# Packing the pair products into 31 columns per sample instead of 32, with matching hidden, score, gram and mask shapes

A Trainium2 kernel in raw Bass, reviewed for correctness before it was run.

## The reference

~~~python
import numpy as np
import jax
import jax.numpy as jnp
def _softmax(x, axis=-1):
    return jax.nn.softmax(x, axis=axis)
def _gelu(x):
    return jax.nn.gelu(x, approximate=True)
def _silu(x):
    return jax.nn.silu(x)
def _sigmoid(x):
    return jax.nn.sigmoid(x)
def _layernorm(x, axis=-1, eps=1e-05):
    m = jnp.mean(x, axis=axis, keepdims=True)
    v = jnp.var(x, axis=axis, keepdims=True)
    return (x - m) / jnp.sqrt(v + eps)
def _scatter_add(tgt, idx, src, axis=0):
    return tgt.at[idx].add(src)
def _segment_sum(src, seg, n):
    return jax.ops.segment_sum(src, seg, n)
kernel_name = 'mk_rec_standalone_d1_rec_r8_4e0ca1'
def setup_inputs(seed: int=0):
    np.random.seed(seed)
    _w = jnp.asarray
    def _rec_inputs():
        import jax
        import jax.numpy as jnp
        _rk = jax.random.key(seed)
        r_x = jnp.stack([jax.random.randint(jax.random.fold_in(jax.random.fold_in(_rk, 1), 0), (2048,), 72, 99964, jnp.int32), jax.random.randint(jax.random.fold_in(jax.random.fold_in(_rk, 1), 1), (2048,), 78, 99917, jnp.int32), jax.random.randint(jax.random.fold_in(jax.random.fold_in(_rk, 1), 2), (2048,), 131, 99898, jnp.int32), jax.random.randint(jax.random.fold_in(jax.random.fold_in(_rk, 1), 3), (2048,), 78, 99862, jnp.int32), jax.random.randint(jax.random.fold_in(jax.random.fold_in(_rk, 1), 4), (2048,), 17, 99945, jnp.int32), jax.random.randint(jax.random.fold_in(jax.random.fold_in(_rk, 1), 5), (2048,), 152, 99949, jnp.int32), jax.random.randint(jax.random.fold_in(jax.random.fold_in(_rk, 1), 6), (2048,), 81, 99775, jnp.int32), jax.random.randint(jax.random.fold_in(jax.random.fold_in(_rk, 1), 7), (2048,), 79, 99885, jnp.int32), jax.random.randint(jax.random.fold_in(jax.random.fold_in(_rk, 1), 8), (2048,), 71, 99987, jnp.int32), jax.random.randint(jax.random.fold_in(jax.random.fold_in(_rk, 1), 9), (2048,), 29, 99954, jnp.int32), jax.random.randint(jax.random.fold_in(jax.random.fold_in(_rk, 1), 10), (2048,), 28, 99945, jnp.int32), jax.random.randint(jax.random.fold_in(jax.random.fold_in(_rk, 1), 11), (2048,), 55, 99939, jnp.int32), jax.random.randint(jax.random.fold_in(jax.random.fold_in(_rk, 1), 12), (2048,), 18, 99907, jnp.int32), jax.random.randint(jax.random.fold_in(jax.random.fold_in(_rk, 1), 13), (2048,), 3, 99946, jnp.int32), jax.random.randint(jax.random.fold_in(jax.random.fold_in(_rk, 1), 14), (2048,), 6, 99946, jnp.int32), jax.random.randint(jax.random.fold_in(jax.random.fold_in(_rk, 1), 15), (2048,), 190, 99935, jnp.int32), jax.random.randint(jax.random.fold_in(jax.random.fold_in(_rk, 1), 16), (2048,), 96, 99865, jnp.int32), jax.random.randint(jax.random.fold_in(jax.random.fold_in(_rk, 1), 17), (2048,), 20, 99964, jnp.int32), jax.random.randint(jax.random.fold_in(jax.random.fold_in(_rk, 1), 18), (2048,), 45, 99917, jnp.int32), jax.random.randint(jax.random.fold_in(jax.random.fold_in(_rk, 1), 19), (2048,), 32, 99942, jnp.int32), jax.random.randint(jax.random.fold_in(jax.random.fold_in(_rk, 1), 20), (2048,), 1, 99938, jnp.int32), jax.random.randint(jax.random.fold_in(jax.random.fold_in(_rk, 1), 21), (2048,), 5, 99978, jnp.int32), jax.random.randint(jax.random.fold_in(jax.random.fold_in(_rk, 1), 22), (2048,), 1, 12483, jnp.int32), jax.random.randint(jax.random.fold_in(jax.random.fold_in(_rk, 1), 23), (2048,), 131, 99973, jnp.int32), jax.random.randint(jax.random.fold_in(jax.random.fold_in(_rk, 1), 24), (2048,), 46, 99986, jnp.int32), jax.random.randint(jax.random.fold_in(jax.random.fold_in(_rk, 1), 25), (2048,), 11, 12488, jnp.int32), jax.random.randint(jax.random.fold_in(jax.random.fold_in(_rk, 1), 26), (2048,), 22, 99973, jnp.int32), jax.random.randint(jax.random.fold_in(jax.random.fold_in(_rk, 1), 27), (2048,), 33, 99714, jnp.int32), jax.random.randint(jax.random.fold_in(jax.random.fold_in(_rk, 1), 28), (2048,), 39, 99987, jnp.int32), jax.random.randint(jax.random.fold_in(jax.random.fold_in(_rk, 1), 29), (2048,), 97, 99990, jnp.int32), jax.random.randint(jax.random.fold_in(jax.random.fold_in(_rk, 1), 30), (2048,), 15, 99971, jnp.int32), jax.random.randint(jax.random.fold_in(jax.random.fold_in(_rk, 1), 31), (2048,), 14, 99990, jnp.int32)], axis=0)
        return r_x
    r_x = _rec_inputs()
    def _L0_rec_setup():
        import jax, jax.numpy as jnp
        import numpy as np
        F = 32
        B = 256
        K = 64
        H = 64
        VOCAB = 12500
        key = jax.random.key(seed)
        ks = jax.random.split(key, 7)
        x = jax.random.randint(ks[0], (F, B), 0, VOCAB)
        emb_v = jax.random.normal(ks[1], (VOCAB, K), jnp.float32) * 0.05
        at_w = jax.random.normal(ks[2], (K, H), jnp.float32) * 0.1
        at_b = jnp.zeros((H,), jnp.float32)
        at_h = jax.random.normal(ks[3], (H, 1), jnp.float32) * 0.1
        p = jax.random.normal(ks[4], (K, 1), jnp.float32) * 0.1
        w0 = jnp.zeros((), jnp.float32)
        w1 = jax.random.normal(ks[5], (VOCAB, 1), jnp.float32) * 0.05
        return {'x': x, 'emb_v': emb_v, 'at_w': at_w, 'at_b': at_b, 'at_h': at_h, 'p': p, 'w0': w0, 'w1': w1}
    _L0_rec_all = _L0_rec_setup()
    _L0_rec_in = {k: v for k, v in _L0_rec_all.items() if k in ('emb_v', 'at_w', 'at_b', 'at_h', 'p', 'w0', 'w1')}
    del _L0_rec_all
    return {'r_x': r_x, 'L0_rec_emb_v': _L0_rec_in['emb_v'], 'L0_rec_at_w': _L0_rec_in['at_w'], 'L0_rec_at_b': _L0_rec_in['at_b'], 'L0_rec_at_h': _L0_rec_in['at_h'], 'L0_rec_p': _L0_rec_in['p'], 'L0_rec_w0': _L0_rec_in['w0'], 'L0_rec_w1': _L0_rec_in['w1']}
def reference(r_x, L0_rec_emb_v, L0_rec_at_w, L0_rec_at_b, L0_rec_at_h, L0_rec_p, L0_rec_w0, L0_rec_w1):
    import jax
    import jax.numpy as jnp
    def _L0_rec_ref(x, emb_v, at_w, at_b, at_h, p, w0, w1):
        import jax, jax.numpy as jnp
        import numpy as np
        F = 32
        B = 256
        K = 64
        H = 64
        VOCAB = 12500
        V = emb_v[x]
        iu, ju = np.triu_indices(F, k=1)
        VV = V[iu] * V[ju]
        hid = jax.nn.relu(jnp.einsum('pbk,kh->pbh', VV, at_w) + at_b)
        score = jnp.einsum('pbh,ho->pbo', hid, at_h)
        pooled = jnp.sum(VV * score, axis=0)
        at_fm_score = pooled @ p
        fm1 = w0 + jnp.sum(w1[x], axis=0)
        logit = at_fm_score + fm1
        prob = jax.nn.sigmoid(logit)
        return prob
    y = _L0_rec_ref(r_x, L0_rec_emb_v, L0_rec_at_w, L0_rec_at_b, L0_rec_at_h, L0_rec_p, L0_rec_w0, L0_rec_w1)
    return y
_drawn_inputs = setup_inputs
def setup_inputs(seed=0):
    import zlib
    import numpy as np
    out = dict(_drawn_inputs(seed))
    spreads = {'L0_rec_at_b': (0.0, 0.8)}
    factors = {'L0_rec_emb_v': 5.784,
     'L0_rec_at_w': 8.0,
     'L0_rec_at_h': 8.0,
     'L0_rec_p': 7.795,
     'L0_rec_w1': 7.883}
    for name, (base, spread) in spreads.items():
        noise = np.random.default_rng([zlib.crc32(name.encode()), seed]).standard_normal(out[name].shape)
        drawn = base * np.exp(spread * noise) if base else spread * noise
        out[name] = jnp.asarray(drawn.astype(out[name].dtype))
    for name, factor in factors.items():
        out[name] = (out[name] * factor).astype(out[name].dtype)
    return out
~~~

## The kernel before

This version passed the check below.

~~~python
import itertools
from contextlib import ExitStack
import concourse.bass as bass
from concourse import mybir
FIELDS, BATCH, EMB, HID, VOCAB = 32, 2048, 64, 64, 12500
QUARTERS = 4
NB = BATCH // QUARTERS
NM = NB // QUARTERS
FILL_M = 4
FILLS = NM // FILL_M
GROUP = FILL_M * QUARTERS
TILES = 2 * FILL_M
GATHERS = 2 * TILES
STEPS = FIELDS // 4
ROUNDS = 2 * STEPS
COLS = GROUP * FIELDS
ORDER = [(s, g) for s in range(STEPS) for g in range(2)]
FIRST_ORDER = [(s, g) for g in range(2) for s in range(STEPS // 2)] + ORDER[ROUNDS // 2:]
TURN_BEFORE, LATE_TURN = 6, 12
LATE_FILLS = (1, 2)
LOOP_BEFORE = 2
SCORED_AFTER = {5: (-1, (6, 7)), 11: (0, (0, 1, 2)), 15: (0, (3, 4, 5))}
LAST_STEPS = (6, 7)
X_SLOTS, H_SLOTS, Z_SLOTS = 4, 8, 3
RAW_SLOT = 5
HALF_FIELDS = FIELDS // 2
ROW = EMB + 1
EMB_AT, W1_AT = (1, 0), (0, EMB)
JOINT = EMB + 2
RUN = VOCAB // 128 // 4 * 4
PIECES = 4
PIECE = RUN // PIECES
MAIN = 128 * RUN
TAIL_RUN = 4
PLAIN_FILLS = 1
TAIL = (VOCAB - MAIN) // TAIL_RUN
GROUP_AFTER = (0, 3, 7, 10)
LANES, IN_FLIGHT, HELD_FILLS = 4, 3, 4
def segments(s):
    low = 2 * s + 1
    return [(2 * s, low, FIELDS, 0), (HALF_FIELDS + 2 * s, 0, low, HALF_FIELDS)]
def turn_before(t):
    return LATE_TURN if isinstance(t, int) and t in LATE_FILLS else TURN_BEFORE
def z_slot(t, r):
    return (r if r < turn_before(t) else r + 1) % Z_SLOTS
TURN_SLOT = TURN_BEFORE % Z_SLOTS
def z_before(t, r):
    if r == 2:
        return -3
    if r < 2:
        return r - 2
    return r - 2 if turn_before(t) <= r < turn_before(t) + 2 else r - 3
def afm_kernel(nc, r_x, emb_v, at_w, at_b, at_h, p, w0, w1, out):
    fp32, bf16 = mybir.dt.float32, mybir.dt.bfloat16
    int32, uint32 = mybir.dt.int32, mybir.dt.uint32
    ALU = mybir.AluOpType
    ACT = mybir.ActivationFunctionType
    AX = mybir.AxisListType
    table = nc.dram_tensor("table", (VOCAB, JOINT), fp32, kind="Internal").ap()
    ctx = ExitStack()
    with ctx:
        def sb(name, shape, dt=fp32):
            return ctx.enter_context(nc.sbuf_tensor(name, shape, dt))
        def ps(name, shape):
            return ctx.enter_context(nc.psum_tensor(name, shape, fp32))
        def sem(name):
            return ctx.enter_context(nc.semaphore(name))
        w_sb = sb("w_sb", [128, HID])
        bias = sb("bias", [128, 1])
        hcol = sb("hcol", [128, 1])
        pcol = sb("pcol", [128, 1])
        pmask = sb("pmask", [128, 2])
        w0_sb = sb("w0_sb", [QUARTERS, 1])
        ident = sb("ident", [128, 128])
        score_w = sb("score_w", [128, STEPS, FIELDS])
        zeros = sb("zeros", [128, COLS], bf16)
        upper = sb("upper", [128, FIELDS])
        jrow_i = sb("jrow_i", [128, FIELDS], int32)
        prow_i = sb("prow_i", [128, 1], int32)
        step_i = sb("step_i", [128, STEPS, FIELDS // STEPS, STEPS], int32)
        own_step = sb("own_step", [128, STEPS, FIELDS])
        bits_i = sb("bits_i", [128, 4], int32)
        row_i = sb("row_i", [128, 1])
        row_q = sb("row_q", [128, 1])
        first_half = sb("first_half", [128, 1])
        upper_first = sb("upper_first", [128, FIELDS])
        lower_last = sb("lower_last", [128, HALF_FIELDS])
        pick_Q = sb("pick_Q", [128, QUARTERS])
        pick = sb("pick", [128, 2 * QUARTERS - 1])
        idx_raw = sb("idx_raw", [128, NB], int32)
        idx = sb("idx", [128, NB], uint32)
        joint_idx = sb("joint_idx", [128, NB], uint32)
        raw_w1 = sb("raw_w1", [128, RUN])
        joined = sb("joined", [128, RUN, JOINT])
        tail = sb("tail", [TAIL, TAIL_RUN, JOINT])
        tail_w1 = sb("tail_w1", [TAIL, TAIL_RUN])
        rows = [sb(f"rows{i}", [128, TILES, 2, ROW]) for i in range(2)]
        V = [sb(f"V{i}", [128, 2 * GROUP, FIELDS]) for i in range(2)]
        pV = sb("pV", [128, 2 * GROUP, 2, 2, FIELDS // 2])
        X = sb("X", [128, X_SLOTS, 2, 2 * COLS])
        H = sb("H", [128, H_SLOTS, 2, 2 * COLS])
        raw = H[:, RAW_SLOT:H_SLOTS, :, :].rearrange("p s h c -> p (s h c)").rearrange("p (r e) -> p r e", e=EMB)
        gram = [sb(f"gram{i}", [128, GROUP, FIELDS]) for i in range(2)]
        gram_last = sb("gram_last", [128, GROUP, HALF_FIELDS])
        prod = sb("prod", [128, GROUP, FIELDS])
        idx_wrap, idx_sum = [z[:, :, :].rearrange("p b j -> p (b j)") for z in (gram[0], prod)]
        part = sb("part", [128, FILLS * GROUP])
        w1_all = sb("w1_all", [128, QUARTERS, NM])
        y_sb = sb("y_sb", [QUARTERS, QUARTERS, NM])
        warm = sb("warm", [QUARTERS, 1])
        Z = ps("Z", [128, Z_SLOTS, 2, COLS])
        SG = [ps(f"SG{i}", [128, GROUP, FIELDS]) for i in range(2)]
        logit = Z[0:QUARTERS, 0:2, :, 0:NM].rearrange("a s h m -> a (s h) m")
        idx_loaded = sem("idx_loaded")
        idx_chain = sem("idx_chain")
        idx_ready = sem("idx_ready")
        w1_loaded = sem("w1_loaded")
        raw_loaded = [sem(f"raw_loaded{k}") for k in range(PIECES)]
        rows_joined = [sem(f"rows_joined{k}") for k in range(PIECES)]
        tail_loaded = sem("tail_loaded")
        w1_joined = sem("w1_joined")
        table_stored = sem("table_stored")
        w_loaded = sem("w_loaded")
        h_loaded = sem("h_loaded")
        p_loaded = sem("p_loaded")
        bias_loaded = sem("bias_loaded")
        w0_loaded = sem("w0_loaded")
        zeros_ready = sem("zeros_ready")
        iotas_ready = sem("iotas_ready")
        mask_chain = sem("mask_chain")
        consts_ready = sem("consts_ready")
        pmask_ready = sem("pmask_ready")
        score_w_cleared = sem("score_w_cleared")
        ident_cleared = sem("ident_cleared")
        ident_ready = sem("ident_ready")
        w1_first = sem("w1_first")
        rows_landed = [sem(f"rows_landed{lane}") for lane in range(LANES)]
        first_turned = sem("first_turned")
        first_v = sem("first_v")
        rows_gathered = [sem(f"rows_gathered{i}") for i in range(2)]
        rows_turned = sem("rows_turned")
        w1_kept = sem("w1_kept")
        v_ready = sem("v_ready")
        pv_ready = sem("pv_ready")
        x_ready = sem("x_ready")
        z_ready = sem("z_ready")
        hid_ready = sem("hid_ready")
        scored = sem("scored")
        gram_ready = sem("gram_ready")
        gram_halves = sem("gram_halves")
        gram_masked = sem("gram_masked")
        prod_ready = sem("prod_ready")
        part_ready = sem("part_ready")
        sigmoid_loaded = sem("sigmoid_loaded")
        logit_ready = sem("logit_ready")
        y_ready = sem("y_ready")
        y_stored = sem("y_stored")
        block = ctx.enter_context(nc.Block())
        def over_fills(eng, fill):
            fill(0, 0, True, False)
            fill(1, 1, False, False)
            fill(2, 0, False, False)
            with eng.Fori(3, FILLS - 2, 2) as t:
                fill(t, 1, False, False)
                fill(t + 1, 0, False, False)
            fill(FILLS - 1, (FILLS - 1) % 2, False, True)
        def gathered(t, parity):
            return 16 * GATHERS // 2 * (t - parity - HELD_FILLS + 2)
        def landed(gathers):
            return 16 * gathers // LANES
        def piece(dram, k):
            return dram[0:MAIN, :].rearrange("(p r) k -> p r k", p=128)[:, k * PIECE:(k + 1) * PIECE, :]
        def last_rows(dram):
            return dram[MAIN:VOCAB, :].rearrange("(p r) k -> p r k", r=TAIL_RUN)
        def load_idx(eng, q):
            eng.dma_start(idx_raw[q * FIELDS:(q + 1) * FIELDS, :], r_x[:, q * NB:(q + 1) * NB]).then_inc(idx_loaded, 16)
        def load_piece(eng, k):
            eng.dma_start(raw[:, k * PIECE:(k + 1) * PIECE, :], piece(emb_v, k)).then_inc(raw_loaded[k], 16)
        def store_piece(eng, k):
            eng.dma_start(piece(table, k), joined[:, k * PIECE:(k + 1) * PIECE, :]).then_inc(table_stored, 16)
        @block.sync
        def _(sp):
            for q in range(QUARTERS // 2):
                load_idx(sp, q)
            for k in range(PIECES):
                load_piece(sp, k)
            sp.dma_start(tail[:, :, 1:1 + EMB], last_rows(emb_v)).then_inc(tail_loaded, 16)
            sp.wait_ge(w1_joined, 4)
            for k in range(PIECES):
                sp.wait_ge(rows_joined[k], 1)
                store_piece(sp, k)
            sp.wait_ge(tail_loaded, 16)
            sp.dma_start(last_rows(table), tail[:, :, :]).then_inc(table_stored, 16)
            sp.wait_ge(y_ready, 1)
            sp.dma_start(out.rearrange("(q a m) o -> a q (m o)", q=QUARTERS, a=QUARTERS), y_sb[:, :, :]).then_inc(y_stored, 16)
            sp.wait_ge(y_stored, 16)
        @block.gpsimd
        def _(pool):
            nc.gpsimd.iota(prow_i[:, :], pattern=[[0, 1]], base=0, channel_multiplier=1)
            nc.gpsimd.iota(step_i[:, :, :, :], pattern=[[1, STEPS], [0, FIELDS // STEPS], [-1, STEPS]], base=0,
                           channel_multiplier=0)
            nc.gpsimd.iota(jrow_i[:, :], pattern=[[1, FIELDS]], base=0, channel_multiplier=0).then_inc(iotas_ready, 1)
            nc.gpsimd.memset(ident[:, :], 0.0).then_inc(ident_cleared, 1)
            pool.wait_ge(ident_cleared, 1)
            nc.gpsimd.affine_select(out=ident[:, :], in_=ident[:, :], compare_op=ALU.not_equal, fill=1.0, base=0,
                                    pattern=[[-1, 128]], channel_multiplier=1).then_inc(ident_ready, 1)
            flat = table.rearrange("v (k o) -> (v k) o", o=1)
            def gather(t, paced=False):
                joint, held = t >= PLAIN_FILLS, t < HELD_FILLS
                source, at_rows = (flat, joint_idx) if joint else (emb_v, idx)
                for g in range(2):
                    for m in range(FILL_M):
                        if paced and g == 0 and m == 0:
                            pool.wait_ge(gram_ready, t - 1)
                        elif paced and m % 2 == 0:
                            pool.wait_ge(z_ready, ROUNDS * (t - 2) + GROUP_AFTER[2 * g + m // 2])
                        for half in range(2):
                            n = GATHERS * t + 2 * (FILL_M * g + m) + half
                            if held and n >= IN_FLIGHT:
                                pool.wait_ge(rows_landed[(n - IN_FLIGHT) % LANES], 16 * ((n - IN_FLIGHT) // LANES + 1))
                            col = (2 * half + g) * NM + t * FILL_M + m
                            c0, c1 = (0, ROW) if joint else (EMB_AT[half], EMB_AT[half] + EMB)
                            arrived = rows_landed[n % LANES] if held else rows_gathered[t % 2]
                            pool.indirect_dma_start(out=rows[t % 2][:, g * FILL_M + m, half, c0:c1], out_offset=None,
                                                    in_=source,
                                                    in_offset=bass.IndirectOffsetOnAxis(ap=at_rows[:, col:col + 1], axis=0)
                                                    ).then_inc(arrived, 16)
            plain_w1 = [(Q, n) for n in range(PLAIN_FILLS * FILL_M) for Q in range(QUARTERS)]
            def gather_w1(Q, n):
                at = bass.IndirectOffsetOnAxis(ap=idx[:, Q * NM + n:Q * NM + n + 1], axis=0)
                pool.indirect_dma_start(out=w1_all[:, Q, n:n + 1], out_offset=None, in_=w1, in_offset=at
                                        ).then_inc(w1_first, 16)
            pool.wait_ge(idx_ready, 1)
            gather(0)
            pool.wait_ge(idx_ready, 4)
            pool.wait_ge(table_stored, 16 * (PIECES + 1))
            gather(1)
            pool.wait_ge(first_turned, 2)
            gather(2)
            for t in range(3, FILLS):
                pool.wait_ge(rows_turned, t - 2)
                pool.wait_ge(w1_kept, 2 * (t - 1 - PLAIN_FILLS))
                gather(t, paced=True)
            for Q, n in plain_w1:
                gather_w1(Q, n)
        @block.vector
        def _(dve):
            nc.vector.memset(zeros[:, :], 0.0).then_inc(zeros_ready, 1)
            dve.wait_ge(idx_loaded, 16 * QUARTERS)
            for k, (m0, m1) in enumerate(((0, FILL_M), (FILL_M, NM))):
                raws, wrap, total, ok = [z[:, :].rearrange("p (a m) -> p a m", a=QUARTERS)[:, :, m0:m1]
                                         for z in (idx_raw, idx_wrap, idx_sum, idx)]
                nc.vector.tensor_scalar(wrap, raws, 0.0, float(VOCAB), ALU.is_lt, ALU.mult).then_inc(idx_chain, 1)
                dve.wait_ge(idx_chain, 2 * k + 1)
                nc.vector.tensor_tensor(total, raws, wrap, ALU.add).then_inc(idx_chain, 1)
                dve.wait_ge(idx_chain, 2 * k + 2)
                nc.vector.tensor_scalar(ok, total, 0.0, float(VOCAB - 1), ALU.max, ALU.min).then_inc(idx_ready, 1)
            dve.wait_ge(idx_ready, 2)
            for half in range(2):
                cols = slice(half * 2 * NM, (half + 1) * 2 * NM)
                nc.vector.tensor_scalar(joint_idx[:, cols], idx[:, cols], float(JOINT), float(half), ALU.mult, ALU.add
                                        ).then_inc(idx_ready, 1)
            dve.wait_ge(w1_loaded, 32)
            for c in (0, 1 + EMB):
                nc.vector.tensor_copy(joined[:, :, c], raw_w1[:, :]).then_inc(w1_joined, 1)
                nc.vector.tensor_copy(tail[:, :, c], tail_w1[:, :]).then_inc(w1_joined, 1)
            for k in range(PIECES):
                dve.wait_ge(raw_loaded[k], 16)
                r0, r1 = k * PIECE, (k + 1) * PIECE
                nc.vector.tensor_copy(joined[:, r0:r1, 1:1 + EMB], raw[:, r0:r1, :]).then_inc(rows_joined[k], 1)
            nc.vector.memset(score_w[:, :, :], 0.0).then_inc(score_w_cleared, 1)
            nc.vector.memset(pick[:, :], 0.0).then_inc(mask_chain, 1)
            dve.wait_ge(iotas_ready, 1)
            dve.wait_ge(mask_chain, 1)
            nc.vector.memset(pick[:, QUARTERS - 1:QUARTERS], 1.0)
            nc.vector.tensor_scalar(bits_i[:, 0:1], prow_i[:, :], 15, 1, ALU.bitwise_and, ALU.logical_shift_left)
            nc.vector.tensor_scalar(bits_i[:, 1:2], prow_i[:, :], 4, 1, ALU.logical_shift_right, ALU.bitwise_and)
            nc.vector.tensor_scalar(bits_i[:, 2:3], prow_i[:, :], 4, 2, ALU.logical_shift_right, ALU.bitwise_and)
            nc.vector.tensor_scalar(bits_i[:, 3:4], prow_i[:, :], 6, None, ALU.logical_shift_right).then_inc(mask_chain, 1)
            dve.wait_ge(mask_chain, 2)
            nc.vector.tensor_tensor(row_i[:, :], bits_i[:, 0:1], bits_i[:, 1:2], ALU.add)
            nc.vector.tensor_tensor(row_q[:, :], bits_i[:, 2:3], bits_i[:, 3:4], ALU.add).then_inc(mask_chain, 1)
            dve.wait_ge(mask_chain, 3)
            nc.vector.tensor_scalar(upper[:, :], jrow_i[:, :], row_i[:, :], None, ALU.is_gt)
            nc.vector.tensor_scalar(first_half[:, :], row_i[:, :], float(HALF_FIELDS), None, ALU.is_lt)
            nc.vector.tensor_scalar(lower_last[:, :], jrow_i[:, HALF_FIELDS:FIELDS], row_i[:, :], None, ALU.is_lt)
            nc.vector.tensor_scalar(own_step[:, :, :], step_i[:, :, :, :].rearrange("p s a e -> p s (a e)"), 0.0, None,
                                    ALU.is_equal)
            nc.vector.tensor_scalar(pick_Q[:, :], jrow_i[:, 0:QUARTERS], row_q[:, :], None, ALU.is_equal).then_inc(mask_chain, 1)
            nc.vector.memset(pmask[:, :], 0.0).then_inc(mask_chain, 1)
            dve.wait_ge(mask_chain, 4)
            nc.vector.tensor_scalar(upper_first[:, :], upper[:, :], first_half[:, :], None, ALU.mult).then_inc(mask_chain, 1)
            dve.wait_ge(mask_chain, 6)
            dve.wait_ge(p_loaded, 32)
            for half in range(2):
                rng = slice(64 * half, 64 * half + 64)
                last = nc.vector.tensor_copy(pmask[rng, half:half + 1], pcol[rng, :])
            last.then_inc(pmask_ready, 1)
            dve.wait_ge(score_w_cleared, 1)
            dve.wait_ge(h_loaded, 32)
            for half in range(2):
                rng = slice(64 * half, 64 * half + 64)
                own = slice(HALF_FIELDS * half, HALF_FIELDS * half + HALF_FIELDS)
                last = nc.vector.tensor_scalar(score_w[rng, :, own], own_step[rng, :, own], hcol[rng, 0:1], None, ALU.mult)
            last.then_inc(consts_ready, 1)
            def mask_gram(t, parity):
                dve.wait_ge(gram_ready, t + 1)
                nc.vector.tensor_tensor(gram_last[:, :, :], SG[parity][:, :, HALF_FIELDS:FIELDS],
                                        lower_last[:, :].unsqueeze(1).to_broadcast([128, GROUP, HALF_FIELDS]), ALU.mult)
                nc.vector.tensor_tensor(gram[parity][:, :, :], SG[parity][:, :, :],
                                        upper_first[:, :].unsqueeze(1).to_broadcast([128, GROUP, FIELDS]), ALU.mult
                                        ).then_inc(gram_halves, 1)
                dve.wait_ge(gram_halves, t + 1)
                nc.vector.tensor_tensor(gram[parity][:, :, 0:HALF_FIELDS], gram[parity][:, :, 0:HALF_FIELDS],
                                        gram_last[:, :, :], ALU.add).then_inc(gram_masked, 1)
            def weigh(t, parity):
                dve.wait_ge(gram_masked, t + 1)
                dve.wait_ge(scored, STEPS * (t + 1))
                nc.vector.tensor_tensor(prod[:, :, :], SG[parity][:, :, :], gram[parity][:, :, :],
                                        ALU.mult).then_inc(prod_ready, 1)
            def sum_pairs(t):
                dve.wait_ge(prod_ready, t + 1)
                nc.vector.tensor_reduce(part[:, bass.ds(t * GROUP, GROUP)], prod[:, :, :], AX.X, ALU.add
                                        ).then_inc(part_ready, 1)
            def products(t, parity, first, last):
                if not first:
                    dve.wait_ge(v_ready, t)
                for r, (s, g) in enumerate(FIRST_ORDER if first else ORDER):
                    if first and r in (0, STEPS // 2):
                        dve.wait_ge(first_v, g + 1)
                    if r == 8:
                        mask_gram(t, parity)
                    if r == 10 and not first:
                        weigh(t - 1, 1 - parity)
                    if r == 12 and not first:
                        sum_pairs(t - 1)
                    if not first:
                        dve.wait_ge(z_ready, ROUNDS * t + r - 2 * X_SLOTS + 1)
                    elif s >= X_SLOTS:
                        dve.wait_ge(z_ready, FIRST_ORDER.index((s - X_SLOTS, g)) + 1)
                    xs = X[:, s % X_SLOTS, :, g * COLS:(g + 1) * COLS].rearrange("p c (b j) -> p c b j", j=FIELDS)
                    for i, p0, p1, shift in segments(s):
                        shape = [128, 2, GROUP, p1 - p0]
                        b0 = g * GROUP
                        vj = V[parity][:, b0:b0 + GROUP, shift + p0:shift + p1].unsqueeze(1).to_broadcast(shape)
                        vi = V[parity][:, b0:b0 + GROUP, i:i + 2].rearrange("p b c -> p c b")
                        xo = xs[:, :, :, p0:p1]
                        last_one = nc.vector.tensor_tensor(xo, vj, vi.unsqueeze(3).to_broadcast(shape), ALU.mult)
                    last_one.then_inc(x_ready, 1)
            over_fills(dve, products)
            weigh(FILLS - 1, (FILLS - 1) % 2)
            sum_pairs(FILLS - 1)
        @block.scalar
        def _(act):
            def keep_v(t, parity):
                act.wait_ge(rows_turned, t)
                if not (isinstance(t, int) and t == 1):
                    act.wait_ge(x_ready, ROUNDS * (t - 1))
                    act.wait_ge(gram_ready, t - 1)
                nc.scalar.copy(V[parity][:, :, :], Z[:, TURN_SLOT, :, :].rearrange("p g (b f) -> p (g b) f", f=FIELDS)
                               ).then_inc(v_ready, 1)
            def keep_pv(t, parity, half):
                if isinstance(t, int) and t == 0:
                    act.wait_ge(first_v, 2)
                    act.wait_ge(pmask_ready, 1)
                else:
                    act.wait_ge(v_ready, t)
                    act.wait_ge(gram_ready, t)
                nc.scalar.activation(pV[:, :, half, :, :], V[parity][:, :, :].rearrange("p b (i c) -> p b c i", c=2),
                                     ACT.Copy, scale=pmask[:, half:half + 1]).then_inc(pv_ready, 1)
            def keep_w1(t, parity):
                for half in range(2):
                    src = rows[parity][:, :, half, W1_AT[half]].rearrange("p (g m) -> p g m", g=2)
                    nc.scalar.copy(w1_all[:, 2 * half:2 * half + 2, bass.ds(t * FILL_M, FILL_M)], src
                                   ).then_inc(w1_kept, 1)
            for q in range(QUARTERS // 2, QUARTERS):
                load_idx(nc.scalar, q)
            nc.scalar.dma_start(raw_w1[:, :], w1[0:MAIN, :].rearrange("(p r) o -> p (r o)", p=128)).then_inc(w1_loaded, 16)
            for half in range(2):
                lo, hi = half * 64, half * 64 + 64
                nc.scalar.dma_start(w_sb[lo:hi, :], at_w).then_inc(w_loaded, 16)
            for half in range(2):
                lo, hi = half * 64, half * 64 + 64
                nc.scalar.dma_start(bias[lo:hi, :], at_b.rearrange("(h o) -> h o", o=1)).then_inc(bias_loaded, 16)
                nc.scalar.dma_start(pcol[lo:hi, :], p).then_inc(p_loaded, 16)
                nc.scalar.dma_start(hcol[lo:hi, :], at_h).then_inc(h_loaded, 16)
            nc.scalar.dma_start(tail_w1[:, :], w1[MAIN:VOCAB, :].rearrange("(p r) o -> p (r o)", r=TAIL_RUN)).then_inc(w1_loaded, 16)
            nc.scalar.dma_start(w0_sb[:, :], w0.to_broadcast([QUARTERS, 1])).then_inc(w0_loaded, 16)
            act.wait_ge(ident_ready, 1)
            nc.scalar.activation(warm[:, :], ident[0:QUARTERS, 0:1], ACT.Sigmoid).then_inc(sigmoid_loaded, 1)
            def first_keep_v(g):
                act.wait_ge(first_turned, g + 1)
                nc.scalar.copy(V[0][:, g * GROUP:(g + 1) * GROUP, :], SG[1][:, :, :]).then_inc(first_v, 1)
            first_keep_v(0)
            act.wait_ge(bias_loaded, 32)
            def relus(t, parity, first, last):
                for r in range(ROUNDS):
                    if not last and not first:
                        late = turn_before(t) == LATE_TURN
                        if r == turn_before(t):
                            keep_v(t + 1, 1 - parity)
                        if r == (14 if late else 12):
                            keep_pv(t + 1, 1 - parity, 0)
                            keep_w1(t + 1, 1 - parity)
                        if r == (15 if late else 14):
                            keep_pv(t + 1, 1 - parity, 1)
                    if first and r == STEPS // 2:
                        first_keep_v(1)
                        for half in range(2):
                            keep_pv(0, 0, half)
                    act.wait_ge(z_ready, ROUNDS * t + r + 1)
                    s, g = (FIRST_ORDER if first else ORDER)[r]
                    if g == 0 and (not first or s >= H_SLOTS):
                        act.wait_ge(scored, STEPS * t + s - H_SLOTS + 1)
                    nc.scalar.activation(H[:, s % H_SLOTS, :, COLS * g:COLS * g + COLS], Z[:, z_slot(t, r), :, :], ACT.Relu,
                                         bias=bias[:, 0:1]).then_inc(hid_ready, 1)
                if first:
                    keep_v(1, 1)
                    for half in range(2):
                        keep_pv(1, 1, half)
                    keep_w1(1, 1)
            over_fills(act, relus)
            act.wait_ge(w0_loaded, 16)
            act.wait_ge(logit_ready, 1)
            nc.scalar.activation(y_sb[:, :, :], logit,
                                 ACT.Sigmoid, bias=w0_sb[:, 0:1]).then_inc(y_ready, 1)
        @block.tensor
        def _(pe):
            def turn(t, parity):
                if isinstance(t, int) and t < HELD_FILLS:
                    for lane in range(LANES):
                        pe.wait_ge(rows_landed[lane], landed(GATHERS * (t + 1)))
                    pe.nop(nofuse=True)
                else:
                    pe.wait_ge(rows_gathered[parity], gathered(t, parity))
                embs = rows[parity][:, :, :, :].rearrange("p t h k -> p t (h k)")
                for g in range(2):
                    for m in range(FILL_M):
                        last = nc.tensor.transpose(Z[:, TURN_SLOT, g, 128 * m:128 * m + 128],
                                                   embs[:, g * FILL_M + m, 1:1 + 2 * EMB], ident[:, :])
                last.then_inc(rows_turned, 1)
            def first_turn(g):
                for lane in range(LANES):
                    pe.wait_ge(rows_landed[lane], landed(GATHERS // 2 * (g + 1)))
                pe.nop(nofuse=True)
                if g == 1:
                    pe.wait_ge(first_v, 1)
                embs = rows[0][:, :, :, :].rearrange("p t h k -> p t (h k)")
                banked = SG[1][:, :, :].rearrange("p b f -> p (b f)")
                for m in range(FILL_M):
                    last = nc.tensor.transpose(banked[:, 128 * m:128 * m + 128],
                                               embs[:, g * FILL_M + m, 1:1 + 2 * EMB], ident[:, :])
                last.then_inc(first_turned, 1)
            def keep_busy(n):
                for _ in range(n):
                    nc.tensor.matmul(SG[0][0:32, :, :], zeros[:, 0:32], zeros[:, :].rearrange("p (b j) -> p b j", j=FIELDS),
                                     start=True, stop=True)
            def hidden(t, r, first, last):
                pe.wait_ge(x_ready, ROUNDS * t + r + 1)
                if r == turn_before(t) + 2 and not first and not last:
                    pe.wait_ge(v_ready, t + 1)
                elif not first or r >= Z_SLOTS:
                    pe.wait_ge(hid_ready, ROUNDS * t + z_before(t, r) + 1)
                pe.nop(nofuse=True)
                s, g = (FIRST_ORDER if first else ORDER)[r]
                for half in range(2):
                    k = slice(64 * half, 64 * half + 64)
                    for par in range(2):
                        done = nc.tensor.matmul(Z[64 * par:64 * par + 64, z_slot(t, r), half, :], w_sb[k, :],
                                                X[k, s % X_SLOTS, par, COLS * g:COLS * g + COLS], start=True, stop=True)
                done.then_inc(z_ready, 1)
            def scores(t, parity, s):
                order = FIRST_ORDER if isinstance(t, int) and t == 0 else ORDER
                pe.wait_ge(hid_ready, ROUNDS * t + order.index((s, 1)) + 1)
                if s == 0:
                    if isinstance(t, int) and t == 0:
                        pe.wait_ge(consts_ready, 1)
                    pe.wait_ge(gram_masked, t + 1)
                for g in range(2):
                    for half in range(2):
                        at = 32 * (2 * g + half)
                        hid = H[:, s % H_SLOTS, half, g * COLS:(g + 1) * COLS]
                        last = nc.tensor.matmul(SG[parity][at:at + 32, :, :], score_w[:, s, :],
                                                hid.rearrange("p (b j) -> p b j", j=FIELDS),
                                                start=(s == 0), stop=(s == STEPS - 1), skip_group_check=True)
                last.then_inc(scored, 1)
            def grams(t, parity):
                pe.wait_ge(pv_ready, 2 * t + 2)
                if not (isinstance(t, int) and t <= 1):
                    pe.wait_ge(prod_ready, t - 1)
                for b in range(GROUP):
                    for g in range(2):
                        for half in range(2):
                            at = 32 * (2 * g + half)
                            last = nc.tensor.matmul(SG[parity][at:at + 32, b, :],
                                                    pV[:, g * GROUP + b, half, :, :].rearrange("p c i -> p (c i)"),
                                                    V[parity][:, g * GROUP + b, :], start=(b == 0), stop=(b == GROUP - 1),
                                                    skip_group_check=True)
                last.then_inc(gram_ready, 1)
            pe.wait_ge(ident_ready, 1)
            first_turn(0)
            pe.wait_ge(zeros_ready, 1)
            keep_busy(6)
            pe.wait_ge(w_loaded, 32)
            def products(t, parity, first, last, rounds=range(ROUNDS)):
                for r in rounds:
                    if r == turn_before(t) and not first and not last:
                        pe.wait_ge(hid_ready, ROUNDS * t + turn_before(t) - Z_SLOTS + 1)
                        turn(t + 1, 1 - parity)
                    hidden(t, r, first, last)
                    if first and r == 3:
                        first_turn(1)
                    if first and r == 5:
                        grams(0, 0)
                    if first and r == ROUNDS - 1:
                        pe.wait_ge(hid_ready, ROUNDS - 1)
                        turn(1, 1)
                    if r in SCORED_AFTER:
                        back, steps = SCORED_AFTER[r]
                        for s in steps:
                            if back == 0:
                                scores(t, parity, s)
                            elif not first:
                                scores(t - 1, 1 - parity, s)
                    if r == ROUNDS - 1 and not last:
                        grams(t + 1, 1 - parity)
            def linear_term():
                pe.wait_ge(w1_first, 16 * QUARTERS * PLAIN_FILLS * FILL_M)
                pe.wait_ge(w1_kept, 2 * (FILLS - PLAIN_FILLS))
                pe.wait_ge(hid_ready, ROUNDS * FILLS)
                for Q in range(QUARTERS):
                    for q in range(QUARTERS):
                        rng = slice(32 * q, 32 * q + 32)
                        nc.tensor.matmul(logit[:, q, :], pick[rng, QUARTERS - 1 - Q:2 * QUARTERS - 1 - Q],
                                         w1_all[rng, Q, :], start=(Q == 0), stop=False,
                                         tile_position=(32 * q, 0), skip_group_check=True)
            head, rest = range(LOOP_BEFORE), range(LOOP_BEFORE, ROUNDS)
            products(0, 0, True, False)
            products(1, 1, False, False)
            products(2, 0, False, False)
            products(3, 1, False, False, head)
            with pe.Fori(3, FILLS - 2, 2) as t:
                products(t, 1, False, False, rest)
                products(t + 1, 0, False, False)
                products(t + 2, 1, False, False, head)
            products(FILLS - 1, (FILLS - 1) % 2, False, True, rest)
            for s in LAST_STEPS:
                scores(FILLS - 1, (FILLS - 1) % 2, s)
            linear_term()
            by_q = part[:, :].rearrange("p (m q) -> p q m", q=QUARTERS)
            for done, m0, m1 in ((FILLS - 1, 0, NM - FILL_M), (FILLS, NM - FILL_M, NM)):
                pe.wait_ge(part_ready, done)
                for q in range(QUARTERS):
                    last = nc.tensor.matmul(logit[:, q, m0:m1], pick_Q[:, :], by_q[:, q, m0:m1],
                                            start=False, stop=True, skip_group_check=True)
            last.then_inc(logit_ready, 1)
_INS = ["r_x", "L0_rec_emb_v", "L0_rec_at_w", "L0_rec_at_b", "L0_rec_at_h", "L0_rec_p", "L0_rec_w0", "L0_rec_w1"]
def kernel(**inputs):
    import numpy as _np
    import concourse.bacc as _bacc
    from concourse import mybir as _mybir
    from concourse.bass_utils import run_bass_kernel_spmd as _run
    nc = _bacc.Bacc("TRN2", target_bir_lowering=False, num_devices=1)
    arrays, args = {}, []
    for name in _INS:
        a = _np.ascontiguousarray(inputs[name])
        if a.ndim == 0:
            a = a.reshape(1, 1)
        arrays[f"in_{name}_dram"] = a
        args.append(nc.dram_tensor(f"in_{name}_dram", a.shape, _mybir.dt.from_np(a.dtype), kind="ExternalInput").ap())
    out = nc.dram_tensor("out_dram", (BATCH, 1), _mybir.dt.float32, kind="ExternalOutput").ap()
    afm_kernel(nc, *args, out)
    r = _run(nc, [arrays], core_ids=[0])
    return r.results[0]["out_dram"]
~~~

## The change

Each step holds only 31 real pairs per sample and parity, so the always-masked 32nd column is dropped from the hidden matmul, the Relu, the score matmul and the mask and sum work. The products are written as skewed runs: the odd field of each pair reads and writes one element further along. Both parities then line up on X columns 1 to 31, and column 0 is a throw-away cell. `V_tile` and `X_tile` each gain one element so that the last run stays in bounds, and the V pad is zeroed.

~~~diff
--- before.py
+++ after.py
@@ -12,18 +12,20 @@
 TILES = 2 * FILL_M
 GATHERS = 2 * TILES
 STEPS = FIELDS // 4
 ROUNDS = 2 * STEPS
-COLS = GROUP * FIELDS
+PAIRS = FIELDS - 1
+COLS = GROUP * PAIRS
+BANK = GROUP * FIELDS
 ORDER = [(s, g) for s in range(STEPS) for g in range(2)]
 FIRST_ORDER = [(s, g) for g in range(2) for s in range(STEPS // 2)] + ORDER[ROUNDS // 2:]
 TURN_BEFORE, LATE_TURN = 6, 12
 LATE_FILLS = (1, 2)
 LOOP_BEFORE = 2
 SCORED_AFTER = {5: (-1, (6, 7)), 11: (0, (0, 1, 2)), 15: (0, (3, 4, 5))}
 LAST_STEPS = (6, 7)
 X_SLOTS, H_SLOTS, Z_SLOTS = 4, 8, 3
-RAW_SLOT = 5
+RAW_SLOT = 4
 HALF_FIELDS = FIELDS // 2
 ROW = EMB + 1
 EMB_AT, W1_AT = (1, 0), (0, EMB)
 JOINT = EMB + 2
@@ -36,10 +38,13 @@
 TAIL = (VOCAB - MAIN) // TAIL_RUN
 GROUP_AFTER = (0, 3, 7, 10)
 LANES, IN_FLIGHT, HELD_FILLS = 4, 3, 4
 def segments(s):
-    low = 2 * s + 1
-    return [(2 * s, low, FIELDS, 0), (HALF_FIELDS + 2 * s, 0, low, HALF_FIELDS)]
+    low = 2 * s
+    return [(low, low + 1, low + 1, PAIRS - low), (HALF_FIELDS + low, HALF_FIELDS - 1, 0, low + 1)]
+def run_of(tile, offset, dims):
+    flat = tile[:, :]
+    return bass.AP(flat.tensor, offset, [list(flat.ap[0])] + dims)
 def turn_before(t):
     return LATE_TURN if isinstance(t, int) and t in LATE_FILLS else TURN_BEFORE
 def z_slot(t, r):
     return (r if r < turn_before(t) else r + 1) % Z_SLOTS
@@ -72,9 +77,9 @@
         pmask = sb("pmask", [128, 2])
         w0_sb = sb("w0_sb", [QUARTERS, 1])
         ident = sb("ident", [128, 128])
         score_w = sb("score_w", [128, STEPS, FIELDS])
-        zeros = sb("zeros", [128, COLS], bf16)
+        zeros = sb("zeros", [128, BANK], bf16)
         upper = sb("upper", [128, FIELDS])
         jrow_i = sb("jrow_i", [128, FIELDS], int32)
         prow_i = sb("prow_i", [128, 1], int32)
         step_i = sb("step_i", [128, STEPS, FIELDS // STEPS, STEPS], int32)
@@ -94,22 +99,24 @@
         joined = sb("joined", [128, RUN, JOINT])
         tail = sb("tail", [TAIL, TAIL_RUN, JOINT])
         tail_w1 = sb("tail_w1", [TAIL, TAIL_RUN])
         rows = [sb(f"rows{i}", [128, TILES, 2, ROW]) for i in range(2)]
-        V = [sb(f"V{i}", [128, 2 * GROUP, FIELDS]) for i in range(2)]
+        V_tile = [sb(f"V{i}", [128, 2 * BANK + 1]) for i in range(2)]
+        V = [v[:, 0:2 * BANK].rearrange("p (b f) -> p b f", f=FIELDS) for v in V_tile]
         pV = sb("pV", [128, 2 * GROUP, 2, 2, FIELDS // 2])
-        X = sb("X", [128, X_SLOTS, 2, 2 * COLS])
+        X_tile = sb("X", [128, X_SLOTS * 4 * BANK + 1])
+        X = X_tile[:, 0:X_SLOTS * 4 * BANK].rearrange("p (s c b j) -> p s c b j", s=X_SLOTS, c=2, j=FIELDS)
         H = sb("H", [128, H_SLOTS, 2, 2 * COLS])
-        raw = H[:, RAW_SLOT:H_SLOTS, :, :].rearrange("p s h c -> p (s h c)").rearrange("p (r e) -> p r e", e=EMB)
+        raw = H[:, RAW_SLOT:H_SLOTS, :, :].rearrange("p s h c -> p (s h c)")[:, 0:RUN * EMB].rearrange("p (r e) -> p r e", e=EMB)
         gram = [sb(f"gram{i}", [128, GROUP, FIELDS]) for i in range(2)]
         gram_last = sb("gram_last", [128, GROUP, HALF_FIELDS])
         prod = sb("prod", [128, GROUP, FIELDS])
         idx_wrap, idx_sum = [z[:, :, :].rearrange("p b j -> p (b j)") for z in (gram[0], prod)]
         part = sb("part", [128, FILLS * GROUP])
         w1_all = sb("w1_all", [128, QUARTERS, NM])
         y_sb = sb("y_sb", [QUARTERS, QUARTERS, NM])
         warm = sb("warm", [QUARTERS, 1])
-        Z = ps("Z", [128, Z_SLOTS, 2, COLS])
+        Z = ps("Z", [128, Z_SLOTS, 2, BANK])
         SG = [ps(f"SG{i}", [128, GROUP, FIELDS]) for i in range(2)]
         logit = Z[0:QUARTERS, 0:2, :, 0:NM].rearrange("a s h m -> a (s h) m")
         idx_loaded = sem("idx_loaded")
         idx_chain = sem("idx_chain")
@@ -245,8 +252,10 @@
                 gather_w1(Q, n)
         @block.vector
         def _(dve):
             nc.vector.memset(zeros[:, :], 0.0).then_inc(zeros_ready, 1)
+            for tile in V_tile:
+                nc.vector.memset(tile[:, 2 * BANK:2 * BANK + 1], 0.0)
             dve.wait_ge(idx_loaded, 16 * QUARTERS)
             for k, (m0, m1) in enumerate(((0, FILL_M), (FILL_M, NM))):
                 raws, wrap, total, ok = [z[:, :].rearrange("p (a m) -> p a m", a=QUARTERS)[:, :, m0:m1]
                                          for z in (idx_raw, idx_wrap, idx_sum, idx)]
@@ -304,24 +313,25 @@
                 last = nc.vector.tensor_scalar(score_w[rng, :, own], own_step[rng, :, own], hcol[rng, 0:1], None, ALU.mult)
             last.then_inc(consts_ready, 1)
             def mask_gram(t, parity):
                 dve.wait_ge(gram_ready, t + 1)
-                nc.vector.tensor_tensor(gram_last[:, :, :], SG[parity][:, :, HALF_FIELDS:FIELDS],
-                                        lower_last[:, :].unsqueeze(1).to_broadcast([128, GROUP, HALF_FIELDS]), ALU.mult)
-                nc.vector.tensor_tensor(gram[parity][:, :, :], SG[parity][:, :, :],
-                                        upper_first[:, :].unsqueeze(1).to_broadcast([128, GROUP, FIELDS]), ALU.mult
+                last = HALF_FIELDS - 1
+                nc.vector.tensor_tensor(gram_last[:, :, 0:last], SG[parity][:, :, HALF_FIELDS:FIELDS - 1],
+                                        lower_last[:, 0:last].unsqueeze(1).to_broadcast([128, GROUP, last]), ALU.mult)
+                nc.vector.tensor_tensor(gram[parity][:, :, 0:PAIRS], SG[parity][:, :, 1:FIELDS],
+                                        upper_first[:, 1:FIELDS].unsqueeze(1).to_broadcast([128, GROUP, PAIRS]), ALU.mult
                                         ).then_inc(gram_halves, 1)
                 dve.wait_ge(gram_halves, t + 1)
-                nc.vector.tensor_tensor(gram[parity][:, :, 0:HALF_FIELDS], gram[parity][:, :, 0:HALF_FIELDS],
-                                        gram_last[:, :, :], ALU.add).then_inc(gram_masked, 1)
+                nc.vector.tensor_tensor(gram[parity][:, :, 0:last], gram[parity][:, :, 0:last],
+                                        gram_last[:, :, 0:last], ALU.add).then_inc(gram_masked, 1)
             def weigh(t, parity):
                 dve.wait_ge(gram_masked, t + 1)
                 dve.wait_ge(scored, STEPS * (t + 1))
-                nc.vector.tensor_tensor(prod[:, :, :], SG[parity][:, :, :], gram[parity][:, :, :],
+                nc.vector.tensor_tensor(prod[:, :, 0:PAIRS], SG[parity][:, :, 0:PAIRS], gram[parity][:, :, 0:PAIRS],
                                         ALU.mult).then_inc(prod_ready, 1)
             def sum_pairs(t):
                 dve.wait_ge(prod_ready, t + 1)
-                nc.vector.tensor_reduce(part[:, bass.ds(t * GROUP, GROUP)], prod[:, :, :], AX.X, ALU.add
+                nc.vector.tensor_reduce(part[:, bass.ds(t * GROUP, GROUP)], prod[:, :, 0:PAIRS], AX.X, ALU.add
                                         ).then_inc(part_ready, 1)
             def products(t, parity, first, last):
                 if not first:
                     dve.wait_ge(v_ready, t)
@@ -337,16 +347,14 @@
                     if not first:
                         dve.wait_ge(z_ready, ROUNDS * t + r - 2 * X_SLOTS + 1)
                     elif s >= X_SLOTS:
                         dve.wait_ge(z_ready, FIRST_ORDER.index((s - X_SLOTS, g)) + 1)
-                    xs = X[:, s % X_SLOTS, :, g * COLS:(g + 1) * COLS].rearrange("p c (b j) -> p c b j", j=FIELDS)
-                    for i, p0, p1, shift in segments(s):
-                        shape = [128, 2, GROUP, p1 - p0]
-                        b0 = g * GROUP
-                        vj = V[parity][:, b0:b0 + GROUP, shift + p0:shift + p1].unsqueeze(1).to_broadcast(shape)
-                        vi = V[parity][:, b0:b0 + GROUP, i:i + 2].rearrange("p b c -> p c b")
-                        xo = xs[:, :, :, p0:p1]
-                        last_one = nc.vector.tensor_tensor(xo, vj, vi.unsqueeze(3).to_broadcast(shape), ALU.mult)
+                    x0, v0 = (4 * (s % X_SLOTS) + g) * BANK, g * BANK
+                    for i, j, at, n in segments(s):
+                        vj = run_of(V_tile[parity], v0 + j, [[1, 2], [FIELDS, GROUP], [1, n]])
+                        vi = run_of(V_tile[parity], v0 + i, [[1, 2], [FIELDS, GROUP], [0, n]])
+                        xo = run_of(X_tile, x0 + at, [[2 * BANK + 1, 2], [FIELDS, GROUP], [1, n]])
+                        last_one = nc.vector.tensor_tensor(xo, vj, vi, ALU.mult)
                     last_one.then_inc(x_ready, 1)
             over_fills(dve, products)
             weigh(FILLS - 1, (FILLS - 1) % 2)
             sum_pairs(FILLS - 1)
@@ -411,9 +419,9 @@
                     act.wait_ge(z_ready, ROUNDS * t + r + 1)
                     s, g = (FIRST_ORDER if first else ORDER)[r]
                     if g == 0 and (not first or s >= H_SLOTS):
                         act.wait_ge(scored, STEPS * t + s - H_SLOTS + 1)
-                    nc.scalar.activation(H[:, s % H_SLOTS, :, COLS * g:COLS * g + COLS], Z[:, z_slot(t, r), :, :], ACT.Relu,
+                    nc.scalar.activation(H[:, s % H_SLOTS, :, COLS * g:COLS * g + COLS], Z[:, z_slot(t, r), :, 0:COLS], ACT.Relu,
                                          bias=bias[:, 0:1]).then_inc(hid_ready, 1)
                 if first:
                     keep_v(1, 1)
                     for half in range(2):
@@ -465,10 +473,11 @@
                 s, g = (FIRST_ORDER if first else ORDER)[r]
                 for half in range(2):
                     k = slice(64 * half, 64 * half + 64)
                     for par in range(2):
-                        done = nc.tensor.matmul(Z[64 * par:64 * par + 64, z_slot(t, r), half, :], w_sb[k, :],
-                                                X[k, s % X_SLOTS, par, COLS * g:COLS * g + COLS], start=True, stop=True)
+                        done = nc.tensor.matmul(Z[64 * par:64 * par + 64, z_slot(t, r), half, 0:COLS], w_sb[k, :],
+                                                X[k, s % X_SLOTS, par, GROUP * g:GROUP * g + GROUP, 1:FIELDS],
+                                                start=True, stop=True)
                 done.then_inc(z_ready, 1)
             def scores(t, parity, s):
                 order = FIRST_ORDER if isinstance(t, int) and t == 0 else ORDER
                 pe.wait_ge(hid_ready, ROUNDS * t + order.index((s, 1)) + 1)
@@ -479,10 +488,10 @@
                 for g in range(2):
                     for half in range(2):
                         at = 32 * (2 * g + half)
                         hid = H[:, s % H_SLOTS, half, g * COLS:(g + 1) * COLS]
-                        last = nc.tensor.matmul(SG[parity][at:at + 32, :, :], score_w[:, s, :],
-                                                hid.rearrange("p (b j) -> p b j", j=FIELDS),
+                        last = nc.tensor.matmul(SG[parity][at:at + 32, :, 0:PAIRS], score_w[:, s, :],
+                                                hid.rearrange("p (b j) -> p b j", j=PAIRS),
                                                 start=(s == 0), stop=(s == STEPS - 1), skip_group_check=True)
                 last.then_inc(scored, 1)
             def grams(t, parity):
                 pe.wait_ge(pv_ready, 2 * t + 2)
~~~

## The check

The check is the build for the chip, then a run in the instruction-level simulator with its race detector on. The run must end, and the outputs must be finite and agree with the reference within bounds. The ways it can end:

A. it passes
B. a data race: two accesses to the same memory (SBUF, PSUM or DRAM) that nothing orders, a PSUM bank conflict among them
C. a semaphore race: a wait that different increments can meet, or an increment or clear that is not ordered with a wait and can change what the wait sees
D. deadlock or hang: instructions wait on each other for ever, whether the build finds the cycle, the simulator stops, or the run times out
E. NaN or inf turns up in an output or on the way
F. wrong values: finite, but they differ from the reference by more than the check allows
G. a read of memory that was never written or still holds another tile's data, or an access out of bounds
H. the build refuses the kernel: no space, an operand or instruction that the hardware rules do not allow, or a check of the builder such as low-precision accumulation
I. the chip stops the program with an error

## The review, before the run

**Index map (safe).** For c=0, segment 2 writes columns 0..2s with j=15..15+2s, and segment 1 writes 2s+1..31 with j equal to the column. For c=1 the skew gives columns 1..2s+1 with j=16..16+2s, then 2s+2..32. Columns `1:FIELDS` therefore hold exactly the 31 valid pairs. Index j-1 (i<16) matches `SG[parity][:, :, 1:FIELDS]`. Index j-16 (i≥16) matches `SG[parity][:, :, HALF_FIELDS:FIELDS - 1]`. No wrong values were found.

**Bounds (safe).** The highest X element is 13·512 + 1025 + 480 + (2s+1) + (30-2s) = 8192, inside 8193. The highest V element is 1024, inside 1025.

**H and raw (safe).** Slots 4..7 hold 4·2·992 = 7936 floats, and `RUN * EMB` is 6144. ACT reaches slot 4 only after z_ready, which follows the DVE copies that read `raw`. H shrinks by 2 KiB, so space is fine.

**Z and SG (safe).** Relu reads only the `0:COLS` that the matmuls write. `weigh` reads only `0:PAIRS`, which the score matmuls write. Column 31 of SG still holds gram data and is not read as a score. Semaphore counts do not change.

**V reads (least trust).** Segment 1 with c=1 covers fields 2s+2..32. Field 32 of sample b is field 0 of sample b+1. For b=15 in group 0 that is element 15·32+32 = 512, the first element of group 1. The pad memset covers only element 1024.

In the first fill, `FIRST_ORDER` runs g=0, s=0..3 first, and round 0 waits only `dve.wait_ge(first_v, g + 1)`, which is 1. At that point ACT has written only `V[0][:, 0:16, :]`. `first_keep_v(1)` stands at `r == STEPS // 2` in `relus`, behind z_ready 4, which itself needs x_ready 4. The write of element 512 is therefore ordered strictly after rounds 0..3 have read it.

No earlier instruction writes that element, so the first segment-1 product of the kernel reads SBUF that was never written, which is NaN in the simulator. The product lands in column 0 of sample 16, c=1, which the PE never reads. The output would stay finite, but the read is real. The old segments stayed inside one sample's 32 fields. Later fills wait for v_ready and are clean.

**X spill writes (second doubt).** Segment 1 with c=1, g=1, b=31 writes column 32, which is (next slot, c=0, b=0, column 0). Segment 2 of round (s+1, 0) writes the same element. In fill 0, rounds 9 (4,1) and 10 (5,0) both write slot 1, column 0. Round 10 waits only for z_ready 2, and no wait covers round 9, so two DVE writes are unordered. The bytes are never read, but a race detector judges accesses.

The existing code guards such same-engine rewrites: `score_w_cleared`, and `mask_chain` between the two `pick` memsets. The Trainium skill's VectorE page warns that the drain between Vector ops does not make dependent accesses visible. Fill 0 rounds 4..6 are ordered by first_v 2. This hazard comes later in the run than the round 0 read.

**PE reads against spills (safe).** Reads start at column 1 and spills touch only column 0, so they share no bytes.

**V pad (safe).** The memset is ordered before the products by the later idx_chain waits on the same engine.

**Build.** The hidden matmul now pairs a flat 496-column output with a [16, 31] moving operand. The element counts agree, and 496 fp32 fit one PSUM bank. A strict shape check could refuse it, which is a small risk. The hand-built patterns keep dim 0 as the partition row, with three free dims as before.

Chances: A 0.12, B 0.26, C 0.01, D 0.01, E 0.20, F 0.01, G 0.32, H 0.06, I 0.01.

Forecast: G

## The result

The version read memory that it had not written, or went out of bounds.

~~~text
RuntimeError: Attempt to read data for sbuf tensor V0 (id: 37) accessed memory that's partially uninitialized
~~~

## The repair

A later version passed the same check. Against the failing version:

~~~diff
--- before.py
+++ after.py
@@ -16,6 +16,7 @@
 PAIRS = FIELDS - 1
 COLS = GROUP * PAIRS
 BANK = GROUP * FIELDS
+V_ROW, X_ROW = FIELDS + 1, PAIRS + 2
 ORDER = [(s, g) for s in range(STEPS) for g in range(2)]
 FIRST_ORDER = [(s, g) for g in range(2) for s in range(STEPS // 2)] + ORDER[ROUNDS // 2:]
 TURN_BEFORE, LATE_TURN = 6, 12
@@ -42,8 +43,7 @@
     low = 2 * s
     return [(low, low + 1, low + 1, PAIRS - low), (HALF_FIELDS + low, HALF_FIELDS - 1, 0, low + 1)]
 def run_of(tile, offset, dims):
-    flat = tile[:, :]
-    return bass.AP(flat.tensor, offset, [list(flat.ap[0])] + dims)
+    return bass.AP(tile.tensor, offset, [list(tile.ap[0])] + dims)
 def turn_before(t):
     return LATE_TURN if isinstance(t, int) and t in LATE_FILLS else TURN_BEFORE
 def z_slot(t, r):
@@ -100,11 +100,10 @@
         tail = sb("tail", [TAIL, TAIL_RUN, JOINT])
         tail_w1 = sb("tail_w1", [TAIL, TAIL_RUN])
         rows = [sb(f"rows{i}", [128, TILES, 2, ROW]) for i in range(2)]
-        V_tile = [sb(f"V{i}", [128, 2 * BANK + 1]) for i in range(2)]
-        V = [v[:, 0:2 * BANK].rearrange("p (b f) -> p b f", f=FIELDS) for v in V_tile]
+        V_tile = [sb(f"V{i}", [128, 2 * GROUP, V_ROW]) for i in range(2)]
+        V = [v[:, :, 0:FIELDS] for v in V_tile]
         pV = sb("pV", [128, 2 * GROUP, 2, 2, FIELDS // 2])
-        X_tile = sb("X", [128, X_SLOTS * 4 * BANK + 1])
-        X = X_tile[:, 0:X_SLOTS * 4 * BANK].rearrange("p (s c b j) -> p s c b j", s=X_SLOTS, c=2, j=FIELDS)
+        X = sb("X", [128, X_SLOTS, 2, 2 * GROUP, X_ROW])
         H = sb("H", [128, H_SLOTS, 2, 2 * COLS])
         raw = H[:, RAW_SLOT:H_SLOTS, :, :].rearrange("p s h c -> p (s h c)")[:, 0:RUN * EMB].rearrange("p (r e) -> p r e", e=EMB)
         gram = [sb(f"gram{i}", [128, GROUP, FIELDS]) for i in range(2)]
@@ -254,7 +253,7 @@
         def _(dve):
             nc.vector.memset(zeros[:, :], 0.0).then_inc(zeros_ready, 1)
             for tile in V_tile:
-                nc.vector.memset(tile[:, 2 * BANK:2 * BANK + 1], 0.0)
+                nc.vector.memset(tile[:, :, FIELDS:V_ROW], 0.0)
             dve.wait_ge(idx_loaded, 16 * QUARTERS)
             for k, (m0, m1) in enumerate(((0, FILL_M), (FILL_M, NM))):
                 raws, wrap, total, ok = [z[:, :].rearrange("p (a m) -> p a m", a=QUARTERS)[:, :, m0:m1]
@@ -348,11 +347,11 @@
                         dve.wait_ge(z_ready, ROUNDS * t + r - 2 * X_SLOTS + 1)
                     elif s >= X_SLOTS:
                         dve.wait_ge(z_ready, FIRST_ORDER.index((s - X_SLOTS, g)) + 1)
-                    x0, v0 = (4 * (s % X_SLOTS) + g) * BANK, g * BANK
+                    x0, v0 = (4 * (s % X_SLOTS) + g) * GROUP * X_ROW, g * GROUP * V_ROW
                     for i, j, at, n in segments(s):
-                        vj = run_of(V_tile[parity], v0 + j, [[1, 2], [FIELDS, GROUP], [1, n]])
-                        vi = run_of(V_tile[parity], v0 + i, [[1, 2], [FIELDS, GROUP], [0, n]])
-                        xo = run_of(X_tile, x0 + at, [[2 * BANK + 1, 2], [FIELDS, GROUP], [1, n]])
+                        vj = run_of(V_tile[parity][:, :, :], v0 + j, [[1, 2], [V_ROW, GROUP], [1, n]])
+                        vi = run_of(V_tile[parity][:, :, :], v0 + i, [[1, 2], [V_ROW, GROUP], [0, n]])
+                        xo = run_of(X[:, :, :, :, :], x0 + at, [[2 * GROUP * X_ROW + 1, 2], [X_ROW, GROUP], [1, n]])
                         last_one = nc.vector.tensor_tensor(xo, vj, vi, ALU.mult)
                     last_one.then_inc(x_ready, 1)
             over_fills(dve, products)
~~~

## Which parts matter

Each of these was run through the same check:

- only the part of the repair at lines 19 to 19 (from `ORDER = [(s, g) for s in range(STEPS) for g in range(2)]`) of the failing version: read memory that it had not written, or went out of bounds, as before
- the repair without its part at lines 45 to 46 (from `flat = tile[:, :]`) of the failing version: passed the check
- the repair without its part at lines 103 to 107 (from `V_tile = [sb(f"V{i}", [128, 2 * BANK + 1]) for i in range(2)]`) of the failing version: was refused by the build ("IndexError: too many indices for AP: access pattern is 2-dimensional, but 3 were indexed /   line 581, in kernel: afm_kernel(nc, *args, out) /   line 253, in afm_kernel: @block.vector")
- the repair without its part at lines 257 to 257 (from `nc.vector.memset(tile[:, 2 * BANK:2 * BANK + 1], 0.0)`) of the failing version: was refused by the build ("IndexError: slice (Some(1024), Some(1025), None) for dimension 1 is out of range [0, 32] for [128, 32, 33] /   line 580, in kernel: afm_kernel(nc, *args, out) /   line 252, in afm_kernel: @block.vector")

## Why

**The fault.** `segments(s)` gives segment 1 as `(low, low + 1, low + 1, PAIRS - low)`, and the product reads its first input with

`vj = run_of(V_tile[parity], v0 + j, [[1, 2], [FIELDS, GROUP], [1, n]])`

The dimension `[1, 2]` moves the run one element further for the odd field. For c=1 the run therefore covers fields 2s+2 to 32, but a sample has only fields 0 to 31. In the packed layout, field 32 of sample b is field 0 of sample b+1.

Within a group, that neighbour has already been written. The last sample of group 0 is the exception. For s=0, g=0, the offsets are v0 + j = 1, c = 1, 15·32 = 480 and k = 30, which sum to 512. Element 512 is field 0 of sample 16, the first element of group 1.

**Order of events.**
- Round 0 of the first fill is `(0, 0)` in `FIRST_ORDER`. It passes `dve.wait_ge(first_v, g + 1)` at first_v = 1.
- At that point `first_keep_v(0)` has written elements 0 to 511 of V0.
- The memset in the vector block has written only element 1024.
- Element 512 is written by `first_keep_v(1)`, which stands at `r == STEPS // 2`. The relus of rounds 0 to 3 come first, and round 3 waits for z_ready 4, which needs x_ready 4.

So the write cannot come before the read. The first product of round 0 reads elements 0 to 512 of V0 (element 0 through `vi`), and of these only element 512 is unwritten. This fits the message's "V0" and "partially uninitialized".

V1 is not exposed. Fill 1 waits for `v_ready`, which follows a copy of all of V[1], and its element 1024 is zeroed.

**The repair.** `V_ROW` is 33, so each sample has its own pad cell. `nc.vector.memset(tile[:, :, FIELDS:V_ROW], 0.0)` zeroes all 32 pads, and the strides in `vj`, `vi` and `v0` become `V_ROW`. The same read now ends at 15·33 + 32 = 527, the pad of sample 15, while sample 16 starts at 528. This cures the read: every byte it touches has been written, and it does not depend on group 1. The product still lands in a cell that the matmul's `1:FIELDS` skips.

**What the partial runs decide.**
- The constants alone fail as before, since nothing uses them yet.
- The `run_of` rewrite has nothing to do with the fault: the repair without it passed.
- The layout and the memset cannot be tested apart this way. Without either one, the build refuses mismatched indexing ("access pattern is 2-dimensional, but 3 were indexed", or slice 1024 to 1025 out of range). Those refusals show that the lines must change together. They do not show that each is needed for the fault.

**Not settled.** `X_ROW` keeps the spill of X inside its own row. In the failing version, rounds 9 and 10 of fill 0 both write column 0 of slot 1 (c=0, sample 0), and the wait in between, for z_ready 2, does not cover round 9. The run stopped at the V0 read, and no run tried the V part without the X part. Whether the race detector would have objected is unknown. By the addresses, the X part has no bearing on the V0 read.

## On a chip

By the code, no harm to the output is to be expected: the chip would read whatever bytes lie at element 512, and the product goes to column 0 of sample 16, c=1, which the matmul's `1:FIELDS` never reads. This rests on the code alone; no run on a chip is shown.

## The review in hindsight

The review was right in both cause and letter. The deciding step was to take the c=1 run of segment 1 to its last element, "15·32+32 = 512", and then ask who had written that element when round 0 passes first_v = 1. Placing `first_keep_v(1)` behind z_ready 4 showed that the write always comes too late, so this was an unwritten read and not a race.

One weakness is that the confidence stayed low, with G at 0.32 and large shares for B and E. The review itself placed the X spill hazard later in the run than the round 0 read. That argued for more weight on G. The message also shows that here the read itself was refused, so E did not arise; this is known from the run.

The X spill remains an open suspicion: the run ended before it, and the repair removed it together with the V fault.

## What to carry to other kernels

When a hand-built access pattern is skewed so that a run passes the end of its row, work out the last element for every group and not only for the end of the tensor. A pad cell at the tensor's end does not cover the boundary between two groups that are filled at different times. For each overrun element, name the instruction that writes it and check that the reader's wait covers that write, even if the result is thrown away: the simulator judges the read, not the use. A pad cell in each row takes a one-element overrun off the neighbour; check that the pad's own write is ordered before the reads.
